# A change to a kernel

A Trainium2 kernel in raw Bass. Each change is traced through the code before it is run; then its result is given, and at the end why.

## The inputs

From the reference program:

~~~python
kernel_name = 'mk_rec_standalone_d1_rec_r8_16b425'
_drawn_inputs = setup_inputs
def setup_inputs(seed: int=0):
    np.random.seed(seed)
    _w = jnp.asarray
    def _rec_inputs():
        import jax
        import jax.numpy as jnp
        _rk = jax.random.key(seed)
        r_input = jax.random.randint(jax.random.fold_in(_rk, 1), (512, 200), 78, 199964, jnp.int32)
        return r_input
    r_input = _rec_inputs()
    def _L0_rec_setup():
        import jax, jax.numpy as jnp
        import numpy as np
        NTOKEN = 25000
        NINP = 64
        def gcn_conv(x, W, b, row, col, num_nodes):
            h = x @ W
            loop = jnp.arange(num_nodes, dtype=row.dtype)
            row_sl = jnp.concatenate([row, loop])
            col_sl = jnp.concatenate([col, loop])
            deg = jax.ops.segment_sum(jnp.ones_like(col_sl, dtype=h.dtype), col_sl, num_segments=num_nodes)
            dinv = jax.lax.rsqrt(jnp.maximum(deg, 1.0))
            norm = dinv[row_sl] * dinv[col_sl]
            msg = h[row_sl] * norm[:, None]
            out = jax.ops.segment_sum(msg, col_sl, num_segments=num_nodes)
            return out + b
        key = jax.random.key(seed)
        k1, k2, k3, k4, k5, k6, k7 = jax.random.split(key, 7)
        B, L, E = (64, 200, 250000)
        inp = jax.random.randint(k1, (B, L), 0, NTOKEN, dtype=jnp.int64 if jax.config.jax_enable_x64 else jnp.int32)
        input_timestamp = jax.random.randint(k2, (B, L), 0, 37500)
        input_id = jax.random.randint(k3, (B,), 0, NTOKEN)
        edge_index = jax.random.randint(k4, (2, E), 0, NTOKEN)
        emb = jax.random.normal(k5, (NTOKEN, NINP), dtype=jnp.float32) * np.sqrt(2.0 / (NTOKEN + NINP))
        emb = emb.at[0].set(0.0)
        W1 = jax.random.normal(k6, (NINP, 2 * NINP), dtype=jnp.float32) * np.sqrt(2.0 / (3 * NINP))
        b1 = jnp.zeros((2 * NINP,), dtype=jnp.float32)
        W2 = jax.random.normal(k7, (2 * NINP, NINP), dtype=jnp.float32) * np.sqrt(2.0 / (3 * NINP))
        b2 = jnp.zeros((NINP,), dtype=jnp.float32)
        return {'input': inp, 'input_timestamp': input_timestamp, 'input_id': input_id, 'edge_index': edge_index, 'emb': emb, 'W1': W1, 'b1': b1, 'W2': W2, 'b2': b2}
    _L0_rec_all = _L0_rec_setup()
    _L0_rec_in = {k: v for k, v in _L0_rec_all.items() if k in ('input_timestamp', 'input_id', 'edge_index', 'emb', 'W1', 'b1', 'W2', 'b2')}
    del _L0_rec_all
    return {'r_input': r_input, 'L0_rec_input_timestamp': _L0_rec_in['input_timestamp'], 'L0_rec_input_id': _L0_rec_in['input_id'], 'L0_rec_edge_index': _L0_rec_in['edge_index'], 'L0_rec_emb': _L0_rec_in['emb'], 'L0_rec_W1': _L0_rec_in['W1'], 'L0_rec_b1': _L0_rec_in['b1'], 'L0_rec_W2': _L0_rec_in['W2'], 'L0_rec_b2': _L0_rec_in['b2']}
def setup_inputs(seed=0):
    import zlib
    import numpy as np
    out = dict(_drawn_inputs(seed))
    spreads = {'L0_rec_b1': (0.0, 0.1), 'L0_rec_b2': (0.0, 0.1)}
    factors = {'L0_rec_emb': 8.0, 'L0_rec_W1': 8.0}
    for name, (base, spread) in spreads.items():
        noise = np.random.default_rng([zlib.crc32(name.encode()), seed]).standard_normal(out[name].shape)
        drawn = base * np.exp(spread * noise) if base else spread * noise
        out[name] = jnp.asarray(drawn.astype(out[name].dtype))
    for name, factor in factors.items():
        out[name] = (out[name] * factor).astype(out[name].dtype)
    return out
~~~

## The kernel

This version passes the check below. Parts that the changes do not touch are left out, as marked.

~~~python
from contextlib import ExitStack
import concourse.bass as bass
from concourse import mybir
F32 = mybir.dt.float32
BF16 = mybir.dt.bfloat16
F16 = mybir.dt.float16
I32 = mybir.dt.int32
U8 = mybir.dt.uint8
U16 = mybir.dt.uint16
ALU = mybir.AluOpType
ACT = mybir.ActivationFunctionType
AX = mybir.AxisListType
P = 128
NODES, FEAT, HID, EDGES = 25000, 64, 128, 250000
LOOKUPS = 512 * 200
NT = -(-NODES // P)
BT = 2
NB = NT // BT
BN = BT * P
ET = 4
EN = ET * P
VP = 4
RW = 512
EP = 125
EC = EDGES // EP
W8 = 8
SORTED = (24, 32, 32, 32, 40, 40, 50)
CHUNKS = len(SORTED)
SORT0 = [sum(SORTED[:c]) for c in range(CHUNKS)]
BATCHED = sum(SORTED)
TILES = [-(-n * W8 * EP // P) for n in SORTED]
GBS = [-(-t // W8) for t in TILES]
GB0 = [sum(GBS[:c]) for c in range(CHUNKS)]
GATHERS = sum(GBS)
VBS = [-(-(t + NB - 1) // W8) for t in TILES]
VB0 = [sum(VBS[:c]) for c in range(CHUNKS)]
BATCHES = sum(VBS)
GT = max(TILES)
WIDTH = [n * W8 for n in VBS]
CV = max(WIDTH)
LAG = (W8 - 1 + NB - 1) // W8
RINGB = 16
RINGT = RINGB * W8
RECIPROCAL = (1 << 18) // RINGT + 1
SLOTS = NB * W8
RANKS = SLOTS // 2
CODE = 4096
HALF = CODE // 2
NIBBLE = 16
SPLIT = 112
OUT_TILES = LOOKUPS // P
OUT_GROUP = 20
OUT_GROUPS = OUT_TILES // OUT_GROUP
OUT_SLOTS = 8
GROUPS = NT // ET
HALF8 = W8 // 2
CREDIT = 2
VISIT_CREDIT = 2 * W8 // 4
ADD_CREDIT = 2 * W8
TRING = 8
RING = 2 * W8
LATE_ADDS = (4, 5, 6, 7)
BEHIND = W8 + len(LATE_ADDS)
FIRST_ALONE = 6
VISITS_AFTER = (0, 4, 8, 10, 8, 8, 12)
ALONE = sum(SORTED[1:]) - FIRST_ALONE + sum(VISITS_AFTER)
UNIT = 4
UNITS = -(-NB // UNIT)
SPAN = 8
FEW = SPAN - 1
SCALED = 14
ON_ACT = (2, 5, 7)
ON_DVE = W8 - len(ON_ACT)
LOW = 2 * P
HIGH = NT // 2
HROW = LOW + 1 + W8
HBUF = 4
HISTW = HBUF * W8 * (HROW + 1) // 2
BY_SIGN = 3
BY_ONEHOT = W8 - BY_SIGN
SHARE = 4
SIGNS = SPAN * BY_SIGN - 1
NOWHERE = 600.0
MARK = 1 << 16
assert NT % ET == 0 and CV <= RW and BATCHED * W8 == EC and GROUPS % 2 and NB == HIGH and BN == LOW and NT % SCALED == 0
assert all(n % SPAN == 0 for n in SORTED[:-1]) and all(n % 2 == 0 for n in SORTED + VISITS_AFTER) and FIRST_ALONE % 2 == 0
assert ALONE <= VB0[CHUNKS - 1] and ALONE + GROUPS <= BATCHES and NB // 2 % 2 and UNITS * SPAN <= SORT0[CHUNKS - 1]
assert OUT_GROUPS * OUT_GROUP == OUT_TILES and OUT_SLOTS * OUT_GROUP <= NT and TRING == W8 and SHARE == HALF8
assert P * NT // NIBBLE + 1 <= HALF and NIBBLE * LOW == CODE and RANKS <= 512 and W8 % SHARE == 0 and HBUF * HIGH <= 2 * NT
assert all(t * RECIPROCAL >> 18 == t // RINGT for t in range(GATHERS * W8)) and GATHERS * W8 * RECIPROCAL < 1 << 23
assert HISTW <= RINGT * FEAT and RINGT <= P and GATHERS * P < 1 << 15
assert CV * P < MARK and MARK // P % RW == 0 and CV <= P * VP and SLOTS + (VP + 4) * NB <= 4 * CV
def dve_rank(k):
    return k - sum(m < k for m in ON_ACT)
def chunk_of(n):
    return max(c for c in range(CHUNKS) if GB0[c] <= n)
def real_tiles(n):
    c = chunk_of(n)
    return min(W8, TILES[c] - (n - GB0[c]) * W8)
def span_parts(c):
    first, end = SORT0[c] // SPAN, (SORT0[c] + SORTED[c]) // SPAN
    cuts = [first] + [x for x in (UNITS - 1, UNITS) if first < x < end] + [end]
    return list(zip(cuts, cuts[1:]))
def unit_block(u):
    return min(u * (UNIT // BT), NB // 2 - UNIT // BT)
def build(nc, r_input, edge_index, embT, W1T, b1, W2, b2, out):
    with ExitStack() as ctx:
        def sb(name, shape, dt):
            return ctx.enter_context(nc.sbuf_tensor(name, shape, dt))
        def sem(name):
            return ctx.enter_context(nc.semaphore(name))
        table = [nc.dram_tensor(f"table{r}", [P * NT, FEAT], F32).ap() for r in range(2)]
        lookup = nc.dram_tensor("lookup", [P * NT + P, FEAT], F32).ap()
        visits_dram = nc.dram_tensor("visits_dram", [2, CHUNKS, P * VP], I32).ap()
        counts_dram = nc.dram_tensor("counts_dram", [CHUNKS, SLOTS], U16).ap()
        acc = sb("acc", [P, NT, FEAT], F32)
        RINGW = RINGT * FEAT
        scratch = sb("scratch", [P, RINGW + 3 * EC], I32)
        rows, cols = (acc[:, a:a + 32, :].bitcast(I32).rearrange("p t f -> p (t f)")[:, 0:EC] for a in (32, 64))
        row_base = acc[:, 96:128, :].bitcast(I32).rearrange("p t f -> p (t f)")[:, 0:EC]
        low_byte, high_byte = (cols.bitcast(U8).rearrange("p (e b) -> p e b", b=4)[:, :, b] for b in range(2))
        digit_i = [scratch[:, RINGW + k * EC:RINGW + (k + 1) * EC] for k in range(2)]
        digit = [d.bitcast(F32) for d in digit_i]
        edge_hi = scratch[:, RINGW + 2 * EC:RINGW + 3 * EC].bitcast(F16)
        ramp = sb("ramp", [P, RW], F16)
        order = sb("order", [P, BN], F16)
        zeros = sb("zeros", [P, 512], F16)
        ones = sb("ones", [P, P], F16)
        before = sb("before", [P, P], BF16)
        after = sb("after", [P, P], BF16)
        itself = sb("itself", [P, P], BF16)
        hi_onehot = sb("hi_onehot", [P, 2, W8, NT], F16)
        lo_rows = scratch[:, 0:HISTW].bitcast(F16).rearrange("p (b j n) -> p b j n", b=HBUF, j=W8)
        hi_rows = hi_onehot[:, :, :, :].rearrange("p b j n -> p (b j n)")[:, 0:HBUF * W8 * HIGH].rearrange("p (b j n) -> p b j n", b=HBUF, j=W8)
        lo_onehot = sb("lo_onehot", [P, 2, W8, P], F16)
        late = sb("late", [P, TRING * CV + 2 * W8 * P + 2 * RING * BN], F16)
        edge_lo = late[:, 0:2 * EC]
        lo_half = late[:, 2 * EC:4 * EC].bitcast(F32)
        emb_sb = late[:, 4 * EC:4 * EC + 4 * UNIT * P // BT].bitcast(F32)
        b1_sb = sb("b1_sb", [HID, 1], F32)
        b2_rep = sb("b2_rep", [P, FEAT], F32)
        w12 = sb("w12", [P, 2 * FEAT], F32)
        c_rep = sb("c_rep", [P, FEAT], F32)
        deg = sb("deg", [P, NT], F32)
        dinv = sb("dinv", [P, NT], F32)
        dtmp = sb("dtmp", [P, NT], F32)
        seed = sb("seed", [P, CHUNKS, SLOTS], U16)
        dec_all = sb("dec", [P, 4 * CV], F32)
        dec = [dec_all[:, k * CV:(k + 1) * CV] for k in range(2)]
        dec_i = [dec_all[:, k * CV:(k + 1) * CV].bitcast(I32) for k in range(2, 4)]
        running = dec_all[:, 0:SLOTS]
        ended = dec_all[:, SLOTS:SLOTS + VP * NB].rearrange("p (k n) -> p k n", k=VP)
        tot, endt = (dec_all[:, SLOTS + (VP + k) * NB:SLOTS + (VP + k + 1) * NB] for k in range(2))
        tot_i, low = (dec_all[:, SLOTS + (VP + k) * NB:SLOTS + (VP + k + 1) * NB].bitcast(I32) for k in range(2, 4))
        visit_no_i = sb("visit_no_i", [P, VP], I32)
        visit_no = sb("visit_no", [P, VP], F32)
        blk_f = sb("blk_f", [P, VP], F32)
        tile_of = sb("tile_of", [P, CHUNKS, VP], F32)
        tile_of_ring = sb("tile_of_ring", [P, VP], F32)
        tile_i = sb("tile_i", [P, VP], I32)
        visit_at = sb("visit_at", [P, 2, CHUNKS * VP], I32)
        ends_batch = sb("ends_batch", [P, 1], F32)
        ends = sb("ends", [P, NB], I32)
        visits = sb("visits", [2, BATCHES * W8], I32)
        blk_onehot = sb("blk_onehot", [P, W8, NB], BF16)
        place_i = sb("place_i", [P, 2, W8], I32)
        prt16 = sb("prt16", [P, W8, 2], F16)
        tcol = sb("tcol", [P, 2, W8], I32)
        prt_onehot = sb("prt_onehot", [P, 2, W8, P], F16)
        at = [0, TRING * CV, TRING * CV + 2 * W8 * P, TRING * CV + 2 * W8 * P + 2 * RING * BN]
        tcol_onehot = late[:, at[0]:at[1]].rearrange("p (r t) -> p r t", r=TRING)
        piece = late[:, at[1]:at[2]].rearrange("p (k j m) -> p k j m", k=2, j=W8)
        source = sb("source", [P, GATHERS * W8], I32)
        target = sb("target", [P, BATCHES * W8], F32)
        w1_sb, w2_sb, b1_rep = (lo_onehot[:, 0, :, :].rearrange("p j m -> p (j m)").bitcast(F32)[:, a:b]
                                for a, b in ((0, 2 * FEAT), (2 * FEAT, 3 * FEAT), (3 * FEAT, 3 * FEAT + P)))
        visit_source = lo_onehot[:, 0, :, :].rearrange("p j m -> p (j m)")[:, 0:2 * CV].bitcast(F32)
        turned = lo_onehot[:, 1, :, :].rearrange("p j m -> p (j m)").bitcast(F32)
        visit_tile = hi_onehot[:, :, :, :].rearrange("p b j n -> p (b j n)")[:, 0:2 * VP * GT].bitcast(F32).rearrange(
            "p (k t) -> p k t", k=VP)
        identity = sb("identity", [P, P], F32)
        target_onehot = late[:, at[2]:at[3]].bitcast(F32).rearrange("p (r n) -> p r n", r=RING)
        distance = sb("distance", [P, 2 * LOW], F16)
        by_group = distance[0:HIGH, :].bitcast(F32)
        sign_half = sb("sign_half", [HIGH, LOW + 1], F32)[:, :]
        summed = sb("summed", [HIGH, 2, CHUNKS, W8], F32)
        counted = sb("counted", [HIGH, CHUNKS, W8], U16)
        zero_col = sb("zero_col", [P, 1], F32)
        one_col = sb("one_col", [P, 1], F32)
        gath = scratch[:, 0:RINGW].bitcast(F32).rearrange("p (k f) -> p k f", k=RINGT)
        ramp_i = target[:, 0:RW].bitcast(I32)
        order_i = target[:, RW:RW + BN].bitcast(I32)
        ask_i = scratch[:, RINGW:RINGW + OUT_TILES]
        spare_row = sb("spare_row", [P, 1], F32)
        ask_f = late[:, 2 * OUT_TILES:4 * OUT_TILES].bitcast(F32)
        out_rows = acc[:, 0:OUT_SLOTS * OUT_GROUP, :].rearrange("p (h k) f -> p h k f", h=OUT_SLOTS)
        ps = ctx.enter_context(nc.psum_tensor("ps", [P, 8, 512], F32))
        rank_ps = ps[:, 0:2, 0:RANKS]
        place_ps = [[ps[:, 2 + k, 0:w] for k in range(2)] for w in WIDTH]
        visit_ps = [ps[:, 4 + k // SHARE, k % SHARE * BT * FEAT:(k % SHARE + 1) * BT * FEAT] for k in range(RING)]
        deg_ps = ps[:, 6, 0:NT]
        onehot_ps, sign_ps = (ps[0:HIGH, k, 0:HROW] for k in (6, 7))
        emb_ps = ps[:, 4, :]
        w_ps = ps[:, 4, :]
        tiles_ps = ps[:, 2, 0:GT]
        turned_ps = ps[0:CV // VP, 3, :]
        cols_loaded = sem("cols_loaded")
        rows_loaded = sem("rows_loaded")
        weights_loaded = sem("weights_loaded")
        ask_loaded = sem("ask_loaded")
        emb_loaded = sem("emb_loaded")
        ints_made = sem("ints_made")
        triangles_made = sem("triangles_made")
        ramps_cast = sem("ramps_cast")
        b1_spread = sem("b1_spread")
        w12_done = sem("w12_done")
        w12_copied = sem("w12_copied")
        emb_multiplied = sem("emb_multiplied")
        emb_copied = sem("emb_copied")
        table_scaled = sem("table_scaled")
        edge_step = sem("edge_step")
        edge_cast = sem("edge_cast")
        halves_made = sem("halves_made")
        hist_onehots = sem("hist_onehots")
        counters_set = sem("counters_set")
        sign_rows = sem("sign_rows")
        sign_copied = sem("sign_copied")
        group_step = sem("group_step")
        turned_degrees = sem("turned_degrees")
        counts_made = sem("counts_made")
        counts_stored = sem("counts_stored")
        counts_spread = sem("counts_spread")
        hist_added = sem("hist_added")
        chunk_counted = sem("chunk_counted")
        counts_copied = sem("counts_copied")
        deg_copied = sem("deg_copied")
        deg_step = sem("deg_step")
        constant_added = sem("constant_added")
        root_taken = sem("root_taken")
        base_step = sem("base_step")
        mark_step = sem("mark_step")
        identity_made = sem("identity_made")
        visits_stored = sem("visits_stored")
        visits_loaded = sem("visits_loaded")
        visit_tiles = sem("visit_tiles")
        turned_made = sem("turned_made")
        turned_copied = sem("turned_copied")
        tiles_made = sem("tiles_made")
        sources_ready = sem("sources_ready")
        rank_zeroed = sem("rank_zeroed")
        rank_seeded = sem("rank_seeded")
        blk_onehots = sem("blk_onehots")
        rank_summed = sem("rank_summed")
        rank_advanced = sem("rank_advanced")
        rank_step = sem("rank_step")
        pieces_ready = sem("pieces_ready")
        tcol_onehots = sem("tcol_onehots")
        columns_placed = sem("columns_placed")
        decode_step = sem("decode_step")
        target_onehots = sem("target_onehots")
        act_onehots = sem("act_onehots")
        distances = sem("distances")
        gathered = [[sem(f"gathered_{which}_{r}") for which in ("even", "odd")] for r in range(2)]
        landed_of = [sem(f"landed_of_{r}") for r in range(2)]
        waits_passed = sem("waits_passed")
# ... lines 266 to 275 left out
        RANK = 6
        DEC = 7
        table_v = [t.rearrange("(g p h) f -> p g h f", p=P, h=BT) for t in table]
        lookup_v = lookup[0:P * NT, :].rearrange("(g p h) f -> p g h f", p=P, h=BT)
        ROUND_TILES = [[sum(real_tiles(m) for m in range(b, n + 1, 2)) for n in range(b, GATHERS, 2)] for b in range(2)]
        def landed(r, n):
            return gathered[r][n % 2], 16 * ROUND_TILES[n % 2][n // 2]
        block = ctx.enter_context(nc.Block())
        @block.sync
        def _(sp):
# ... lines 286 to 295 left out
            def spread_counts(a, b):
                sp.dma_start(counts_dram[a:b, :].rearrange("c (n j) -> n c j", j=W8), counted[:, a:b, :]).then_inc(counts_stored, 16)
                sp.wait_ge(counts_stored, 16 if a == 0 else 2 * 16)
                sp.dma_start(seed[:, a:b, :], counts_dram[a:b, :].rearrange("(a c) k -> a c k", a=1).broadcast_to(
                    [P, b - a, SLOTS])).then_inc(counts_spread, 16)
            for u in range(UNITS):
                if u > 0:
                    sp.wait_ge(emb_multiplied, u)
                for h in range(2):
                    first = (unit_block(u) + h * (NB // 2)) * BN
                    sp.dma_start(emb_sb[h * FEAT:(h + 1) * FEAT, :], embT[:, first:first + UNIT * P]).then_inc(emb_loaded, 16)
                if u == COUNTS_SPAN:
                    sp.wait_ge(counts_made, 1)
                    spread_counts(0, 1)
# ... lines 310 to 321 left out
            def count_landings(r):
                for n in range(GATHERS):
                    sp.wait_ge(*landed(r, n))
                    sp.sem_inc(landed_of[r], P)
# ... lines 326 to 361 left out
                def gather(place, t, batch):
                    pool.indirect_dma_start(
                        out=place, out_offset=None, in_=table[r],
                        in_offset=bass.IndirectOffsetOnAxis(ap=source[:, t:t + 1], axis=0)).then_inc(batch, 16)
# ... lines 366 to 394 left out
        def _(act):
# ... lines 396 to 414 left out
            def sign_batch(s, b, first=BY_ONEHOT):
                act.wait_ge(hist_added, s + 1)
                for j in range(first, W8):
                    act.activation(lo_rows[0:EP, b, j, 0:LOW + 1], ramp[0:EP, 0:LOW + 1], ACT.Sign,
                                   bias=lo_half[0:EP, bass.ds(s * W8 + j, 1)], scale=-1.0).then_inc(sign_rows, 1)
            def sign_span(i):
                for k in range(SPAN):
                    sign_batch(i * SPAN + k, k % HBUF, first=BY_ONEHOT + (k == FEW))
            def copy_unit(u, n):
                act.wait_ge(emb_multiplied, u + 1)
                act.copy(acc[:, :, :].rearrange("p (s t) f -> p s t f", s=2)[:, :, bass.ds(n, UNIT), :],
                         emb_ps.rearrange("p (q s f) -> p s q f", s=2, f=FEAT)).then_inc(emb_copied, 1)
            def copy_counts(c):
                act.wait_ge(hist_added, SORT0[c] + SORTED[c] + HBUF)
                act.copy(summed[:, 0, c, :], onehot_ps[:, LOW + 1:HROW]).then_inc(counts_copied, 1)
                act.copy(summed[:, 1, c, :], sign_ps[:, LOW + 1:HROW]).then_inc(counts_copied, 1)
            for c in range(CHUNKS):
                for a, b in span_parts(c):
# ... lines 433 to 436 left out
                    if a == UNITS - 1:
                        copy_unit(a, unit_block(a) * BT)
                for s in range((SORT0[c] + SORTED[c]) // SPAN * SPAN, SORT0[c] + SORTED[c]):
                    sign_batch(s, s % HBUF)
                copy_counts(c)
            act.activation(sign_half, sign_ps[:, 0:LOW + 1], ACT.Copy, scale=0.5).then_inc(sign_copied, 1)
            def scale_column(s, j, b):
                if j % HALF8 == 0:
                    act.wait_ge(columns_placed, s * 2 + (j // HALF8 + 1))
                for k in range(2):
                    made = act.activation(piece[0:EP, k, j, :], prt_onehot[0:EP, b, j, :], ACT.Copy,
                                          scale=digit[k][0:EP, bass.ds(s * W8 + j, 1)])
                made.then_inc(pieces_ready, 1)
            def act_onehot(g, k, odd):
                n = g * len(ON_ACT) + ON_ACT.index(k)
                act.wait_ge(act_onehots, n + 1)
                act.activation(distance[:, 0:BN], order[:, :], ACT.Abs, bias=target[:, bass.ds(g * W8 + k, 1)], scale=-1.0).then_inc(distances, 1)
                act.wait_ge(distances, n + 1)
                act.wait_ge(visits_multiplied, g * 2 + (k // SHARE + 1 + VISIT_CREDIT - RING // SHARE))
                act.activation(target_onehot[:, odd * W8 + k, :], distance[:, 0:BN], ACT.Relu, bias=one_col[:, 0:1],
                               scale=-1.0).then_inc(act_onehots, 1)
            def columns(s, b, between=None, odd=0):
                for j in range(W8):
                    if j % (W8 // 2) == 0:
                        act.wait_ge(rank_step, s * RANK + (RANK - 1 + j // (W8 // 2)))
                    scale_column(s, j, b)
                    if between is not None and j in (2, 5):
                        act_onehot(between, ON_ACT[1 + j // 5], odd)
            def visit_batch(g, odd):
                for k in ON_ACT:
                    act_onehot(g, k, odd)
            def both(s, b, g, odd):
                act_onehot(g, ON_ACT[0], odd)
                columns(s, b, between=g, odd=odd)
# ... lines 471 to 474 left out
            columns(1, 1)
            for i in range(1, SORTED[0] // 2):
                for b in range(2):
                    columns(i * 2 + b, b)
            g = 0
            for c in range(1, CHUNKS):
                s, end = SORT0[c], SORT0[c] + SORTED[c]
                if c == 1:
                    for i in range(0, FIRST_ALONE // 2):
                        for b in range(2):
                            columns(s + i * 2 + b, b)
                    s += FIRST_ALONE
                    act.wait_ge(decode_step, DEC)
                for i in range(0, (end - s) // 2):
# ... lines 489 to 492 left out
                for a in range(2):
                    act.dma_start(visits_dram[a, c].rearrange("(p k) -> p k", p=P),
                                  visit_at[:, a, c * VP:(c + 1) * VP]).then_inc(visits_stored, 16)
                for k in range(VISITS_AFTER[c]):
                    visit_batch(g + k, k % 2)
                    if k == 0:
                        act.wait_ge(visits_stored, 2 * 16 * (c + 1))
                        act.dma_start(visits[:, VB0[c] * W8:(VB0[c] + VBS[c]) * W8], visits_dram[:, c, 0:VBS[c] * W8]).then_inc(visits_loaded, 16)
                g += VISITS_AFTER[c]
                act.wait_ge(decode_step, (c + 1) * DEC)
            end, ended_at = act.alloc_register("end"), act.alloc_register("ended_at")
            def scale_block(r, n, by, step):
                act.load([ended_at], ends[0:1, bass.ds(n, 1)])
                act.reg_alu(end, ended_at, CODE - 1, ALU.bitwise_and)
                if r == 1:
                    act.reg_alu(end, end, BATCHES * W8, ALU.add)
                act.wait_ge(visits_added, end)
                act.wait_ge(constant_added, n * BT + (r * NT + BT))
                for k in range(BT):
                    tile = acc[:, bass.ds(n * BT + k, 1), :].rearrange("p a f -> p (a f)")
                    act.activation(tile, tile, ACT.Copy, scale=by[:, bass.ds(n * BT + k, 1)]).then_inc(step, 1)
            def store_pair(table, n, step, written):
                act.wait_ge(step, n * ET + ET)
                act.dma_start(table[:, bass.ds(n * (ET // BT), ET // BT), :, :],
                              acc[:, bass.ds(n * ET, ET), :].rearrange("p (g h) f -> p g h f", h=BT)).then_inc(written, 16)
# ... lines 518 to 530 left out
        def _(pe):
            def clear(bank_ap):
                return pe.matmul(bank_ap, zeros[:, 0:P], zeros[:, 0:bank_ap.shape[1]], start=True, stop=False,
                                 skip_group_check=True)
            def add(dst, lhsT, rhs):
                return pe.matmul(dst, lhsT, rhs, start=False, stop=False, skip_group_check=True)
# ... lines 537 to 550 left out
            def count_batch(s, b, signs, first=BY_ONEHOT):
                pe.wait_ge(hist_onehots, s * 2 + 2)
                for j in range(W8):
                    if j == first:
                        pe.wait_ge(sign_rows, signs)
                    last = add(onehot_ps if j < first else sign_ps, hi_rows[0:EP, b, j, :],
                               lo_rows[0:EP, b, j, 0:HROW])
                last.then_inc(hist_added, 1)
            def multiply_unit(u):
                pe.wait_ge(emb_loaded, u * 32 + 32)
                pe.wait_ge(emb_copied, u + 1)
                nodes = emb_sb.rearrange("f (g p h) -> f g h p", p=P, h=BT)
                for q in range(UNIT):
                    last = pe.matmul(emb_ps[:, q * 2 * FEAT:(q + 1) * 2 * FEAT], nodes[:, q // BT, q % BT, :], w12[:, :],
                                     start=True, stop=True)
                last.then_inc(emb_multiplied, 1)
            def count_span(i, with_unit):
                for k in range(SPAN):
                    count_batch(i * SPAN + k, k % HBUF, i * SIGNS + min((k + 1) * BY_SIGN, SIGNS), first=BY_ONEHOT + (k == FEW))
                    if with_unit and k == SPAN // 2 - 1:
                        multiply_unit(i)
            for c in range(CHUNKS):
                if c > 0:
                    pe.wait_ge(counts_copied, 2 * c)
                for a, b in span_parts(c):
                    for i in range(a, b):
                        count_span(i, a < UNITS)
                spans = (SORT0[c] + SORTED[c]) // SPAN
                for s in range(spans * SPAN, SORT0[c] + SORTED[c]):
                    count_batch(s, s % HBUF, spans * SIGNS + (s - spans * SPAN + 1) * BY_SIGN)
            pe.wait_ge(group_step, 2)
            for h in range(2):
# ... lines 583 to 586 left out
            def rank_before(s):
                pe.wait_ge(blk_onehots, s + 1)
                for h in range(2):
                    last = add(rank_ps[:, h, :], before[0:EP, :], halves[0:EP, h, :])
                last.then_inc(rank_summed, 1)
            def rank_rest(s):
                pe.wait_ge(rank_step, s * RANK + 1)
                for counted_by in (after, itself):
                    for h in range(2):
                        last = add(rank_ps[:, h, :], counted_by[0:EP, :], halves[0:EP, h, :])
                last.then_inc(rank_advanced, 1)
            def place_column(s, j, c):
                pe.wait_ge(pieces_ready, s * W8 + (j + 1 + PIECE_CREDIT))
                pe.wait_ge(tcol_onehots, s * W8 + (j + 1))
                for k in range(2):
                    last = add(place_ps[c][k], piece[0:EP, k, j, :], tcol_onehot[0:EP, j % TRING, 0:WIDTH[c]])
                if j % HALF8 == HALF8 - 1:
                    last.then_inc(columns_placed, 1)
            place_of = [pe.alloc_register(f"place_of_{k}") for k in range(W8)]
            needed = pe.alloc_register("needed")
            def load_places(r, g):
                pe.load(place_of, visits[1:2, bass.ds((g - r * BATCHES) * W8, W8)])
                pe.reg_alu(needed, place_of[W8 - 1], (1 << 15) - P, ALU.bitwise_and)
                pe.reg_alu(place_of[W8 - 1], place_of[W8 - 1], P - 1, ALU.bitwise_and)
            def wait_landed(r):
                pe.wait_ge(landed_of[r], needed)
# ... lines 613 to 628 left out
            def plain_batch(r, g, odd, alone=False):
                load_places(r, g)
                wait_landed(r)
                for k in range(W8):
                    multiply_visit(r, g, k, odd, alone)
            def turn_sources(c):
                pe.wait_ge(decode_step, c * DEC + DEC)
                pe.wait_ge(sources_ready, c + 1)
                for k in range(VP):
                    last = pe.matmul(turned_ps[0:WIDTH[c] // VP, k * P:(k + 1) * P],
                                     visit_source.rearrange("p (i k) -> p k i", k=VP)[:, k, 0:WIDTH[c] // VP],
                                     identity[:, :], start=True, stop=True)
                last.then_inc(turned_made, 1)
            def pick_tiles(c):
                pe.wait_ge(turned_copied, c + 1)
                pe.wait_ge(visit_tiles, c * VP + VP)
                for k in range(VP):
                    last = pe.matmul(tiles_ps[:, 0:TILES[c]], turned[0:WIDTH[c] // VP, k * P:(k + 1) * P], visit_tile[0:WIDTH[c] // VP, k, 0:TILES[c]],
                                     start=(k == 0), stop=(k == VP - 1))
                last.then_inc(tiles_made, 1)
            def open_chunk(c):
                if c > 0:
                    pe.wait_ge(sources_ready, c + 1)
                for k in range(2):
                    clear(place_ps[c][k])
# ... lines 654 to 657 left out
            def place_batch(s, c):
                rank_before(s + 1)
                for j in range(W8):
                    place_column(s, j, c)
                    if j == 1:
                        rank_rest(s + 1)
            def both(s, c, g, odd, more=True):
                load_places(0, g)
                if more:
                    rank_before(s + 1)
                wait_landed(0)
                for k in range(W8):
                    multiply_visit(0, g, k, odd)
                    place_column(s, k, c)
                    if more and k == 2:
                        rank_rest(s + 1)
            for i in range(0, SORTED[0] // 2 - 1):
                for b in range(2):
                    place_batch(i * 2 + b, 0)
            place_batch(SORTED[0] - 2, 0)
            pe.wait_ge(rank_seeded, 4)
            place_batch(SORTED[0] - 1, 0)
            pe.wait_ge(identity_made, 1)
            turn_sources(0)
            pick_tiles(0)
            g = 0
            for c in range(1, CHUNKS):
                s, end = SORT0[c], SORT0[c] + SORTED[c]
                open_chunk(c)
                if c == 1:
                    for i in range(0, FIRST_ALONE // 2):
                        for b in range(2):
                            place_batch(s + i * 2 + b, c)
                    s += FIRST_ALONE
                    pe.wait_ge(visits_loaded, 16)
                more = c + 1 < CHUNKS
# ... lines 694 to 701 left out
                turn_sources(c)
                for k in range(VISITS_AFTER[c]):
                    plain_batch(0, g + k, k % 2)
                    if k == 0:
                        pick_tiles(c)
                g += VISITS_AFTER[c]
                pe.wait_ge(visits_loaded, 16 * (c + 1))
            def visits_alone(r, first, count):
                for i in range(0, count // 2):
                    for b in range(2):
                        plain_batch(r, i * 2 + (first + b), (first + b) % 2, alone=True)
                if count % 2:
                    plain_batch(r, first + count - 1, (first + count - 1) % 2, alone=True)
# ... lines 715 to 717 left out
        def _(dve):
# ... lines 719 to 724 left out
            def chain(step, first=0):
                n = [first]
                def link(ins):
                    n[0] += 1
                    ins.then_inc(step, 1)
                    dve.wait_ge(step, n[0])
                return link
            E = slice(0, EP)
# ... lines 733 to 740 left out
            def rows_equal(place, width, of_row, digits):
                pairs = [EP, digits.shape[1], width // 2, 2]
                return dve.tensor_tensor(place.rearrange("p j (w r) -> p j w r", r=2),
                                         of_row.rearrange("p (w r) -> p w r", r=2).unsqueeze(1).broadcast_to(pairs),
                                         digits.unsqueeze(2).broadcast_to(pairs), ALU.is_equal)
# ... lines 746 to 754 left out
            def digit_rows(s, b, first=BY_ONEHOT):
                dve.wait_ge(hist_added, s + 1)
                rows_equal(lo_rows[E, b, 0:first, 0:LOW], LOW, ramp[E, 0:LOW],
                           edge_lo[E, bass.ds(s * (2 * W8), 2 * first)].rearrange("p (j r) -> p j r", r=2)).then_inc(hist_onehots, 1)
                rows_equal(hi_rows[E, b, :, :], HIGH, ramp[E, 0:HIGH],
                           edge_hi[E, bass.ds(s * (2 * W8), 2 * W8)].rearrange("p (j r) -> p j r", r=2)).then_inc(hist_onehots, 1)
            def digit_spans(a, b):
                for i in range(a, b):
                    for k in range(SPAN):
                        digit_rows(i * SPAN + k, k % HBUF, first=BY_ONEHOT + (k == FEW))
            def base_numbers(c, part):
                n = [c * BASE_STEPS + BASE_AT[part]]
                if part > 0:
                    dve.wait_ge(base_step, n[0])
                def step(ins):
                    n[0] += 1
                    ins.then_inc(base_step, 1)
                    if n[0] < c * BASE_STEPS + BASE_AT[part + 1]:
                        dve.wait_ge(base_step, n[0])
# ... lines 774 to 821 left out
            def seed_ranks(c):
                dve.wait_ge(base_step, (c + 1) * BASE_STEPS)
                dve.wait_ge(rank_advanced, SORT0[c] + 1)
                for h in range(2):
                    half = slice(h * W8 // 2, (h + 1) * W8 // 2)
                    dve.tensor_scalar(rank_ps[:, h, :].rearrange("p (j n) -> p j n", n=NB),
                                      seed[:, c, :].rearrange("p (n j) -> p j n", j=W8)[:, half, :],
                                      -1.0, None, ALU.add).then_inc(rank_seeded, 1)
# ... lines 830 to 832 left out
            marked(dve.tensor_scalar(ends_batch[:, :], tile_i[:, 0:1], float(W8 - 1), float(P), ALU.is_equal, ALU.mult))
            digit_spans(0, COUNTS_SPAN)
            dve.wait_ge(counts_copied, 2)
            dve.tensor_tensor(counted[:, 0, :], summed[:, 0, 0, :], summed[:, 1, 0, :], ALU.add).then_inc(counts_made, 1)
            digit_spans(COUNTS_SPAN, BASE_SPAN)
            for k in range(BASE_PARTS):
                base_numbers(0, k)
            dve.wait_ge(rank_zeroed, 1)
            seed_ranks(0)
            digit_spans(BASE_SPAN, BATCHED // SPAN)
            for s in range(BATCHED // SPAN * SPAN, BATCHED):
                digit_rows(s, s % HBUF)
            step = chain(group_step)
# ... lines 846 to 853 left out
            def degrees():
                dve.wait_ge(turned_degrees, 1)
                root(dve.tensor_scalar(deg[:, :].rearrange("p (g h) -> p g h", h=2), deg_ps.rearrange("p (h g) -> p g h", h=2),
                                       1.0, 1.0, ALU.add, ALU.max))
            def roots():
                dve.wait_ge(root_taken, 1)
                root(dve.reciprocal(dinv[:, :], dtmp[:, :]))
                root(dve.tensor_tensor(dtmp[:, :], dinv[:, :], dinv[:, :], ALU.mult))
                root(dve.tensor_tensor(dtmp[:, :], dtmp[:, :], deg[:, :], ALU.mult))
                root(dve.tensor_scalar(dtmp[:, :], dtmp[:, :], -0.5, 1.5, ALU.mult, ALU.add))
                root(dve.tensor_tensor(dinv[:, :], dinv[:, :], dtmp[:, :], ALU.mult))
            def root_products():
                root(dve.tensor_tensor(dtmp[:, :], dinv[:, :], dinv[:, :], ALU.mult))
                root(dve.tensor_tensor(deg[:, :], deg[:, :], dinv[:, :], ALU.mult))
            def scale_table(k):
                tiles = slice(k * SCALED, (k + 1) * SCALED)
                if k == 0:
                    dve.wait_ge(emb_copied, UNITS + 1)
                dve.tensor_tensor(acc[:, tiles, :], acc[:, tiles, :], dinv[:, tiles].unsqueeze(2).broadcast_to([P, SCALED, FEAT]),
                                  ALU.mult).then_inc(table_scaled, 1)
            def constant_tiles(r, row, n, done):
                dve.wait_ge(visits_added, done)
                for k in range(ET):
                    tile = acc[:, bass.ds(n * ET + k, 1), :].rearrange("p a f -> p (a f)")
                    dve.scalar_tensor_tensor(tile, row[:, :], deg[:, bass.ds(n * ET + k, 1)], tile, ALU.mult,
                                             ALU.add).then_inc(constant_added, 1)
                dve.wait_ge(constant_added, n * ET + (r * NT + ET))
            def find_asked():
                step = chain(ask_step)
                dve.wait_ge(ask_loaded, 16)
                step(dve.tensor_scalar(ask_f, ask_i[:, :], 0.0, float(NODES), ALU.is_lt, ALU.mult))
                step(dve.tensor_tensor(ask_f, ask_f, ask_i[:, :], ALU.add))
                step(dve.tensor_scalar(ask_i[:, :], ask_f, 0.0, float(NODES - 1), ALU.max, ALU.min))
                step(dve.tensor_scalar(spare_row[:, :], visit_no[:, 0:1], 1.0 / VP, float(P * NT - (NODES - 1)), ALU.mult, ALU.add))
                step(dve.tensor_scalar(ask_f, ask_f, float(NODES), spare_row[:, 0:1], ALU.is_ge, ALU.mult))
                step(dve.tensor_tensor(ask_i[:, :], ask_i[:, :], ask_f, ALU.add))
            block_of = [dve.alloc_register(f"block_of_{k}") for k in range(W8)]
            def block_onehots(s):
                dve.wait_ge(rank_advanced, s + 1)
                rows_equal(blk_onehot[E, :, :], NB, ramp[E, 0:NB],
                           edge_hi[E, bass.ds(s * (2 * W8), 2 * W8)].rearrange("p (j r) -> p j r", r=2)).then_inc(blk_onehots, 1)
            def least_ranks(s):
                dve.wait_ge(rank_summed, s + 1)
                with nc.allow_low_precision(reason="a whole number"):
                    dve.tensor_reduce(place_i[E, 0, :].rearrange("p (h j) -> p h j", h=2),
                                      rank_ps[E, :, :].rearrange("p h (j n) -> p h j n", n=NB), AX.X,
                                      ALU.min).then_inc(rank_step, 1)
            def cut_places(s, b):
                dve.wait_ge(rank_step, s * RANK + 1)
                dve.tensor_scalar(place_i[E, 1, :], place_i[E, 0, :], P - 1, None, ALU.bitwise_and).then_inc(rank_step, 1)
                dve.tensor_scalar(tcol[E, b, :], place_i[E, 0, :], 7, RW - 1, ALU.logical_shift_right,
                                  ALU.bitwise_and).then_inc(rank_step, 1)
            def cast_places(s):
                dve.wait_ge(rank_step, s * RANK + 2)
                dve.tensor_copy(prt16[E, :, :], place_i[E, 1, :].unsqueeze(2).broadcast_to([EP, W8, 2])).then_inc(rank_step, 1)
            def partition_onehots(s, b, h):
                half = slice(h * W8 // 2, (h + 1) * W8 // 2)
                if h == 0:
                    dve.wait_ge(rank_step, s * RANK + 4)
                    dve.wait_ge(pieces_ready, s * W8 + (PIECE_CREDIT - W8))
                rows_equal(prt_onehot[E, b, half, :], P, ramp[E, 0:P], prt16[E, half, :]).then_inc(rank_step, 1)
            def column_onehot(s, j, b, c):
                if j % HALF8 == 0:
                    dve.wait_ge(columns_placed, s * 2 + (j // HALF8 + 1))
                dve.tensor_scalar(tcol_onehot[E, j % TRING, 0:WIDTH[c]], ramp[E, 0:WIDTH[c]], tcol[E, b, j:j + 1], None,
                                  ALU.is_equal).then_inc(tcol_onehots, 1)
            def load_blocks(r, g):
                dve.load(block_of, visits[0:1, bass.ds((g - r * BATCHES) * W8, W8)])
            def target_onehot_of(r, g, k, odd, alone=False):
                if not alone and k in ON_ACT:
                    return
                dve.wait_ge(visits_multiplied, g * 2 + (k // SHARE + 1 + VISIT_CREDIT - RING // SHARE))
                dve.tensor_scalar(target_onehot[:, odd * W8 + k, :], order[:, :], target[:, bass.ds((g - r * BATCHES) * W8 + k, 1)], None,
                                  ALU.is_equal).then_inc(target_onehots, 1)
            def add_visit(g, k, odd):
                if k % SHARE == 0:
                    dve.wait_ge(visits_multiplied, g * 2 + (k // SHARE + 1 + VISIT_CREDIT))
                dve.wait_ge(visits_added, g * W8 + (k + ADD_CREDIT))
                blk = dve.snap(block_of[k], min_val=0, max_val=NB - 1)
                dst = acc[:, bass.ds(blk * BT, BT), :]
                dve.tensor_tensor(dst, dst, visit_ps[odd * W8 + k].rearrange("p (n f) -> p n f", f=FEAT),
                                  ALU.add).then_inc(visits_added, 1)
            def visit_batch(r, g, odd, late=True, add=True, alone=True):
                for k in range(W8):
                    target_onehot_of(r, g, k, odd, alone)
                    if k < len(LATE_ADDS):
                        if late:
                            add_visit(g - 2, LATE_ADDS[k], odd)
                    elif add:
                        if k == len(LATE_ADDS):
                            load_blocks(r, g - 1)
                        add_visit(g - 1, k - len(LATE_ADDS), 1 - odd)
            def last_adds(r, g, odd):
                for k in LATE_ADDS:
                    add_visit(g - 1, k, 1 - odd)
                load_blocks(r, g)
                for k in range(W8):
                    add_visit(g, k, odd)
            def decode(c):
                dve.wait_ge(columns_placed, (SORT0[c] + SORTED[c]) * 2 + CREDIT)
                n = [0]
                def link(ins):
                    n[0] += 1
                    ins.then_inc(decode_step, 1)
                    if n[0] < DEC:
                        dve.wait_ge(decode_step, c * DEC + n[0])
                w = WIDTH[c]
                link(dve.tensor_scalar(dec_i[0][:, 0:w], place_ps[c][1], float(HALF), None, ALU.add))
                link(dve.tensor_scalar(dec_i[1][:, 0:w], dec_i[0][:, 0:w], 8, None, ALU.logical_shift_right))
                link(dve.tensor_scalar(dec_i[0][:, 0:w], dec_i[0][:, 0:w], LOW - 1, None, ALU.bitwise_and))
                link(dve.scalar_tensor_tensor(dec[1][:, 0:w], place_ps[c][0], float(NIBBLE), dec_i[1][:, 0:w], ALU.mult, ALU.add))
                link(dve.tensor_scalar(visit_source[:, 0:w], dec[1][:, 0:w], -float(NIBBLE), 0.0, ALU.add, ALU.max))
                link(dve.tensor_scalar(dec[0][:, 0:w], place_ps[c][0], 0.0, NOWHERE, ALU.is_equal, ALU.mult))
                link(dve.tensor_tensor(target[:, VB0[c] * W8:(VB0[c] + VBS[c]) * W8], dec[0][:, 0:w], dec_i[0][:, 0:w], ALU.add))
            def spread_tiles(c):
                for k in range(VP):
                    dve.tensor_scalar(visit_tile[0:WIDTH[c] // VP, k, 0:TILES[c]], ramp[0:WIDTH[c] // VP, 0:TILES[c]], tile_of_flat[0:WIDTH[c] // VP, c * VP + k:c * VP + k + 1],
                                      None, ALU.is_equal).then_inc(visit_tiles, 1)
            def copy_turned(c):
                dve.wait_ge(turned_made, c + 1)
                dve.tensor_copy(turned[0:WIDTH[c] // VP, :], turned_ps[0:WIDTH[c] // VP, :]).then_inc(turned_copied, 1)
            def copy_tiles(c):
                dve.wait_ge(tiles_made, c + 1)
                dve.tensor_copy(source[:, GB0[c] * W8:GB0[c] * W8 + TILES[c]], tiles_ps[:, 0:TILES[c]]).then_inc(sources_ready, 1)
            tile_of_flat = tile_of[:, :, :].rearrange("p c k -> p (c k)")
            dve.wait_ge(edge_step, EDGE_STEPS)
            def first_places(s):
                block_onehots(s)
                least_ranks(s)
                cut_places(s, 0)
                cast_places(s)
                for h in range(2):
                    partition_onehots(s, 0, h)
            first_places(0)
            degrees()
            def sort_batch(s, b, c):
                block_onehots(s + 1)
                column_onehot(s, 0, b, c)
                column_onehot(s, 1, b, c)
                least_ranks(s + 1)
                column_onehot(s, 2, b, c)
                cut_places(s + 1, 1 - b)
                column_onehot(s, 3, b, c)
                cast_places(s + 1)
                partition_onehots(s + 1, 1 - b, 0)
                column_onehot(s, 4, b, c)
                partition_onehots(s + 1, 1 - b, 1)
                for j in range(5, W8):
                    column_onehot(s, j, b, c)
            for s in range(SORTED[0]):
                if s == SORTED[0] - 1:
                    seed_ranks(1)
                sort_batch(s, s % 2, 0)
                if s == 1:
                    roots()
                elif 1 < s < 2 + NT // SCALED:
                    scale_table(s - 2)
                if 0 <= s - BASE_FROM < BASE_PARTS:
                    base_numbers(1, s - BASE_FROM)
            decode(0)
            spread_tiles(0)
            copy_turned(0)
            root_products()
            copy_tiles(0)
            def both(s, c, b, g, odd, late=True, add=True, last=False):
                if not last:
                    block_onehots(s + 1)
                target_onehot_of(0, g, 0, odd)
                column_onehot(s, 0, b, c)
                if late:
                    add_visit(g - 2, 4, odd)
                target_onehot_of(0, g, 1, odd)
                if late:
                    add_visit(g - 2, 5, odd)
                column_onehot(s, 1, b, c)
                target_onehot_of(0, g, 3, odd)
                if not last:
                    least_ranks(s + 1)
                if late:
                    add_visit(g - 2, 6, odd)
                column_onehot(s, 2, b, c)
                if not last:
                    cut_places(s + 1, 1 - b)
                if late:
                    add_visit(g - 2, 7, odd)
                column_onehot(s, 3, b, c)
                if add:
                    load_blocks(0, g - 1)
                target_onehot_of(0, g, 4, odd)
                if add:
                    add_visit(g - 1, 0, 1 - odd)
                if not last:
                    cast_places(s + 1)
                column_onehot(s, 4, b, c)
                target_onehot_of(0, g, 6, odd)
                if add:
                    add_visit(g - 1, 1, 1 - odd)
                if not last:
                    partition_onehots(s + 1, 1 - b, 0)
                column_onehot(s, 5, b, c)
                if not last:
                    partition_onehots(s + 1, 1 - b, 1)
                if add:
                    add_visit(g - 1, 2, 1 - odd)
                column_onehot(s, 6, b, c)
                if add:
                    add_visit(g - 1, 3, 1 - odd)
                column_onehot(s, 7, b, c)
            g = 0
            for c in range(1, CHUNKS):
                s, end = SORT0[c], SORT0[c] + SORTED[c]
                more = c + 1 < CHUNKS
                if c == 1:
                    for i in range(0, FIRST_ALONE // 2):
                        for b in range(2):
                            sort_batch(s + i * 2 + b, b, c)
                    s += FIRST_ALONE
                    dve.wait_ge(visits_loaded, 16)
                    for b in range(2):
                        both(s + b, c, b, g + b, b, late=False, add=b > 0)
                    s, g = s + 2, g + 2
                parts = BASE_PARTS if more else 0
                half = (end - s - 2 - parts) // 4 * 2
                if half > 0:
                    for i in range(0, half // 2):
                        for b in range(2):
                            both(s + i * 2 + b, c, b, g + i * 2 + b, b)
                for k in range(parts):
                    both(s + half + k, c, k % 2, g + half + k, k % 2)
                    base_numbers(c + 1, k)
                if end - s - 2 > half + parts:
                    for i in range(0, (end - s - 2 - parts - half) // 2):
                        for b in range(2):
                            both(s + half + parts + i * 2 + b, c, b, g + half + parts + i * 2 + b, b)
                g += end - s
                both(end - 2, c, 0, g - 2, 0)
                if more:
                    seed_ranks(c + 1)
                both(end - 1, c, 1, g - 1, 1, last=not more)
                decode(c)
                spread_tiles(c)
                copy_turned(c)
                for k in range(VISITS_AFTER[c]):
                    visit_batch(0, g + k, k % 2, alone=False)
                    if k == 0:
                        copy_tiles(c)
                g += VISITS_AFTER[c]
                dve.wait_ge(visits_loaded, 16 * (c + 1))
            dve.wait_ge(decode_step, CHUNKS * DEC)
            def constant_batches(r, row, g):
                first = g * W8 + (W8 - BEHIND + ADD_CREDIT)
                for i in range(0, GROUPS // 2):
                    for b in range(2):
                        visit_batch(r, i * 2 + (g + b), (g + b) % 2)
                        constant_tiles(r, row, i * 2 + b, i * (2 * W8) + (first + b * W8))
                visit_batch(r, g + GROUPS - 1, (g + GROUPS - 1) % 2)
                constant_tiles(r, row, GROUPS - 1, first + (GROUPS - 1) * W8)
            def plain_batches(r, g, count):
                for i in range(0, count // 2):
                    for b in range(2):
                        visit_batch(r, i * 2 + (g + b), (g + b) % 2)
                if count % 2:
                    visit_batch(r, g + count - 1, (g + count - 1) % 2)
            constant_batches(0, c_rep, ALONE)
            plain_batches(0, ALONE + GROUPS, BATCHES - ALONE - GROUPS)
            last_adds(0, BATCHES - 1, (BATCHES - 1) % 2)
            dve.wait_ge(visits_added, BATCHES * W8 + ADD_CREDIT)
            find_asked()
            dve.wait_ge(second_written, 16 * GROUPS)
            for b in range(2):
                visit_batch(1, BATCHES + b, (BATCHES + b) % 2, late=False, add=b > 0)
            constant_batches(1, b2_rep, BATCHES + 2)
            plain_batches(1, BATCHES + 2 + GROUPS, BATCHES - 2 - GROUPS)
            last_adds(1, 2 * BATCHES - 1, (2 * BATCHES - 1) % 2)
            dve.wait_ge(visits_added, 2 * BATCHES * W8 + ADD_CREDIT)
PIECE_CREDIT = 2 * W8
BASE_AT = (0, 1, 6, 9, 10, 12, 14, 15, 17, 22, 25)
BASE_STEPS = BASE_AT[-1]
BASE_PARTS = len(BASE_AT) - 1
BASE_FROM = SORTED[0] - 1 - BASE_PARTS
COUNTS_SPAN = 3
BASE_SPAN = 8
ASK_STEPS = 6
EDGE_STEPS = 4
def kernel(**inputs):
    import numpy as np
    import concourse.bacc as bacc
    from concourse.bass_utils import run_bass_kernel_spmd
    emb = np.asarray(inputs["L0_rec_emb"])
    embT = np.zeros((FEAT, NT * P), emb.dtype)
    embT[:, 0:NODES] = emb.T
    arrays = {
        "r_input": np.ascontiguousarray(np.asarray(inputs["r_input"]).reshape(-1)),
        "edge_index": np.ascontiguousarray(inputs["L0_rec_edge_index"]),
        "embT": embT,
        "W1T": np.ascontiguousarray(np.asarray(inputs["L0_rec_W1"]).T),
        "b1": np.ascontiguousarray(inputs["L0_rec_b1"]),
        "W2": np.ascontiguousarray(inputs["L0_rec_W2"]),
        "b2": np.ascontiguousarray(inputs["L0_rec_b2"]),
    }
    nc = bacc.Bacc("TRN2", target_bir_lowering=False, num_devices=1)
    args = [nc.dram_tensor(name, a.shape, mybir.dt.from_np(a.dtype), kind="ExternalInput").ap() for name, a in arrays.items()]
    args.append(nc.dram_tensor("out", [LOOKUPS, FEAT], F32, kind="ExternalOutput").ap())
    build(nc, *args)
    r = run_bass_kernel_spmd(nc, [arrays], core_ids=[0])
    return r.results[0]["out"].reshape(512, 200, FEAT)
~~~

## The check

Each version is built for the chip and then run in the instruction-level simulator with its race detector on. The run must end, and the outputs must be finite and agree with the reference within bounds. A version can fail by a data race, a semaphore race, a deadlock, NaN or inf, wrong values, a read of memory that it has not written, or a refusal by the build. The simulator fills memory that was never written with NaN and refuses most reads of bytes that still belong to an earlier tile.

## Change 1, to the kernel above

~~~diff
--- before.py
+++ after.py
@@ -24,7 +24,7 @@
 EP = 125
 EC = EDGES // EP
 W8 = 8
-SORTED = (24, 32, 32, 32, 40, 40, 50)
+SORTED = (32, 40, 40, 40, 40, 32, 26)
 CHUNKS = len(SORTED)
 SORT0 = [sum(SORTED[:c]) for c in range(CHUNKS)]
 BATCHED = sum(SORTED)
@@ -61,8 +61,8 @@
 RING = 2 * W8
 LATE_ADDS = (4, 5, 6, 7)
 BEHIND = W8 + len(LATE_ADDS)
-FIRST_ALONE = 6
-VISITS_AFTER = (0, 4, 8, 10, 8, 8, 12)
+FIRST_ALONE = 8
+VISITS_AFTER = (0, 12, 12, 12, 12, 18, 8)
 ALONE = sum(SORTED[1:]) - FIRST_ALONE + sum(VISITS_AFTER)
 UNIT = 4
 UNITS = -(-NB // UNIT)
@@ -1131,7 +1131,7 @@
 BASE_STEPS = BASE_AT[-1]
 BASE_PARTS = len(BASE_AT) - 1
 BASE_FROM = SORTED[0] - 1 - BASE_PARTS
-COUNTS_SPAN = 3
+COUNTS_SPAN = SORTED[0] // SPAN
 BASE_SPAN = 8
 ASK_STEPS = 6
 EDGE_STEPS = 4
~~~

### Trace

1. The hunks, in diff order.
- `SORTED` becomes (32, 40, 40, 40, 40, 32, 26). This alters TILES, GBS, VBS, WIDTH, CV, GT, GATHERS and BATCHES; the sizes of `late`, `dec_all`, `target`, `visits` and `source`; the `place_ps` widths in banks 2 and 3; and every wait built on SORT0.
- `FIRST_ALONE` becomes 8 and `VISITS_AFTER` becomes (0, 12, 12, 12, 12, 18, 8). These alter ALONE and the trips on ACT, PE and DVE.
- `COUNTS_SPAN` becomes `SORTED[0] // SPAN` = 4. It touches SP's `if u == COUNTS_SPAN` and DVE's `digit_spans(0, COUNTS_SPAN)`.

2. Derived sizes.
- The SORTED sum is 250, so 250·8 = 2000 = EC.
- SORT0 = 0, 32, 72, 112, 152, 192, 224.
- TILES = 250, 313 ×4, 250, 204. GBS = 32, 40 ×4, 32, 26, so GATHERS = 250.
- VBS = 44, 52 ×4, 44, 38, so BATCHES = 334. VB0 = 0, 44, 96, 148, 200, 252, 296.
- WIDTH = 352, 416 ×4, 352, 304, so CV = 416 and GT = 313.

3. Asserts.
- 1568 <= 4·416 = 1664 holds. GATHERS·P = 32000 < 32768. 416·128 = 53248 < 65536.
- The reciprocal is 2049. Its excess t/262144 stays below 1/128 for t < 2000, so every quotient is right.
- UNITS·SPAN = 200 <= 224. All chunks but the last divide by 8.
- ALONE = 218 − 8 + 74 = 284 <= 296, and 284 + 49 = 333 <= 334. None fires.

4. Do the aliases still fit?
- `late` holds 3328 + 2048 + 8192 = 13568 halves, and `emb_sb` ends at 9024.
- `piece` now starts at 3328, over more of `edge_lo` (0 to 4000). DVE's last `edge_lo` read feeds the histogram. ACT writes `piece` only after `rank_step`, which DVE raises later through `rank_summed`. PE's `rank_before` in turn waits `blk_onehots`, after all `digit_rows`.
- `ask_f` is halves 1600 to 3200, inside the idle `tcol_onehot` area.
- `visit_source` needs 832 of 1024 halves, and `visit_tile` needs 2504 of 3136. `dec_all` scratch ends at 1568 of 1664.
- Memory shrinks overall.

5. Does the count handshake for chunk 0 close? PE finishes spans 0..3, so `hist_added` reaches 32 plus its credit HBUF, which meets `copy_counts(0)`. ACT raises `counts_copied` to 2; DVE waits 2 after `digit_spans(0, 4)` and raises `counts_made`. SP at u = 4 has already had `emb_multiplied` 4, from units 0..3, all loaded earlier. PE's chunk 1 needs only `counts_copied` 2. No cycle. A stale 3 would have made DVE wait for span 3 before issuing it; the new expression avoids that.

6. Span parts. Spans are 0–4, 4–9, 9–14, 14–19, 19–24, 24–28, 28–31. Chunk 5 cuts into (24, 25) and (25, 28). PE calls units only for a < 25, so units 0..24 are each multiplied once. ACT's printed `if a == UNITS - 1` copies unit 24. The loop over earlier units is left out. Trailing batches 248 and 249 belong to chunk 6.

7. Sort of chunk 0. BASE_FROM = 32 − 1 − 10 = 21, so `base_numbers(1, ·)` runs at s = 21..30 and `seed_ranks(1)` at s = 31. It waits `rank_advanced` 33, reached by `rank_rest(31)` in `place_batch(30)` given the credit. PE waits `rank_seeded` 4 before `place_batch(31)`. Scaling occupies s = 2..15, before BASE_FROM.

8. DVE trips per chunk. Chunk 1: 8 alone, 2 starters, then 30 = 8 + 10 + 10 + 2. Chunks 2 to 4: 40 = 14 + 10 + 14 + 2. Chunk 5: 32 = 10 + 10 + 10 + 2. Chunk 6: 26 = 12 + 12 + 2. Starts are even, so buffer parity holds.

9. Does any visit run ahead of its decoded chunk? g ends each chunk, extras included, at 44, 96, 148, 200, 250, 284. The limits VB0[c] are 44, 96, 148, 200, 252, 296. Chunk 1's last visit is 43, in chunk 0's columns, and `wait_ge(visits_loaded, 16 * (c + 1))` precedes visit 44. ACT's `wait_ge(decode_step, (c + 1) * DEC)` guards `target`. Four equalities, none exceeded.

10. The tail.
- `plain_batches(0, 333, 1)` has a zero-trip loop, then the odd branch runs batch 333. `last_adds(0, 333, 1)` follows. PE's 50 batches match 49 + 1.
- In round 1, after `visit_batch` 336, `visits_added` is 336·8 − 4 + 16 = 336·8 + 12, equal to `first`.
- `ends` must stay below 4096; 2672 + 16 does.

11. PSUM. `turned_ps` has 104 partitions and is sliced to 88, 104 or 76; `tiles_ps` uses 313 columns. `clear(place_ps[c][k])` covers each chunk's own width, and the Trainium skill's PSUM page says `first_mm` clears the whole bank's bits, so growth from 352 to 416 starts clean.

12. GATHERS goes from odd to even. `landed` splits by n % 2 per round, and SP's count stays below 2^15. The pool loops, `base_numbers` and `multiply_visit` are left out or partly so; nothing printed ties them to an odd count.

13. No printed line fails. The riskiest access is visit 43 reading `visits` and `target` at the edge of chunk 0, closed by VB0[1] = 44. A pass is forecast, with remaining doubt in the unprinted pool waits.

Verdict before the run: it passes the check (chance of passing: 87 in 100).

### Result

The version passed the check.

## Why change 1 passed

A near version failed with a data race:

~~~text
RaceCondition: Single-core race (core 0)
READ(visits) without proper synchronization with prior op WRITE(visits) that updates visits_loaded to 80, but this READ only waited on visits_loaded >= 64. The prior op is SDMA packets on HWDGE queue of Activation (qActDynamicHW) engines 0,1 (#11 on engine 0).
Prior Instruction I-25219 : ACT DMACopy wait:S[visits_stored]>=160 out=[dt.int32@visits_set+1600:[[2672, 2], [1, 416]]] in=[dt.int32@visits_dram_set+2048:[[3584, 2], [1, 416]]] queue=qActDynamicHW mode=Copy oob_is_err=True cce_op=AluOpType.bypass single_packet=False ant_dge_precooked=True  update:S[visits_loaded]+=16
[cut]
~~~

From that version to this one:

~~~diff
--- before.py
+++ after.py
@@ -63,5 +63,5 @@
 BEHIND = W8 + len(LATE_ADDS)
 FIRST_ALONE = 8
-VISITS_AFTER = (0, 12, 12, 12, 14, 16, 8)
+VISITS_AFTER = (0, 12, 12, 12, 12, 18, 8)
 ALONE = sum(SORTED[1:]) - FIRST_ALONE + sum(VISITS_AFTER)
 UNIT = 4
~~~

The tight place is how many visits run before their columns of `visits` are loaded. While chunk c is sorted, PE and DVE have waited only `visits_loaded` up to 16·c (16 for c = 1, then `16 * (c + 1)` at each chunk's end), so the code's rule is that g may not pass VB0[c].

With `VISITS_AFTER = (0, 12, 12, 12, 12, 18, 8)`, g ends chunks 1 to 6 at 44, 96, 148, 200, 250 and 284, against limits 44, 96, 148, 200, 252 and 296. Chunk 4 stops at batch 199.

The near version has 14 there, so g reaches 202, and batches 200 and 201 belong to chunk 4 itself. The message fits: the write starts at element 1600 = 200·8, is 416 wide, brings `visits_loaded` to 80, and the read had waited only for 64. ACT issues that load inside the same extra visits, at `k == 0`. The reader is cut from the message; likely it is PE's `load_places`, with DVE's `load_blocks` open to the same fault.

The asserts cannot see this: both versions sum to 74, so ALONE is 284 in each. A DMA's data has landed only at its full semaphore count, as the Trainium skill's DMA page states, so waiting for 64 covers nothing of that load.

On a chip. No chip run of this version is shown, and a pass in the simulator leaves that open.

The trace in hindsight. The forecast was right. Step 9 decided it: it set the running g against VB0[c] for every chunk and found four equalities, which is exactly where the near version breaks, two batches over in chunk 4. Step 13 names visit 43 and VB0[1]; visit 199 and VB0[4] are equally tight. The recounts of steps 2, 3, 8 and 10 hold (GATHERS 250, BATCHES 334, ALONE 284). Steps 6 and 12 rested partly on left-out lines: ACT's copies of units before 24, the pool loops, `base_numbers` and `multiply_visit`. The simulator's pass settles those doubts for the checker only.

To carry over. When a per-chunk work schedule is retuned, check the running total at every chunk boundary against the data already waited for there; an assert on the grand total misses a shift of two between neighbouring chunks.
